# A change to a kernel

A Trainium2 kernel in Tile. Each change is traced through the code before it is run; then its result is given, and at the end why.

## The inputs

From the reference program:

~~~python
kernel_name = 'mk_macaron_d4_jaxref_r8_46a4c3'
~~~

The reference program's inputs, by name, type and shape:

~~~text
L0_attn_x: float32 [2, 1024, 128]
L0_attn_log_A: float32 [128]
L0_attn_B_w: float32 [128, 128]
L0_attn_B_b: float32 [128]
L0_attn_C_w: float32 [128, 128]
L0_attn_C_b: float32 [128]
L0_ffn_cn_w1: float32 [128, 128]
L0_ffn_cn_b1: float32 [128]
L0_ffn_cn_w2: float32 [128, 64]
L0_ffn_cn_b2: float32 [64]
L0_ffn_cn_w3: float32 [64, 32]
L0_ffn_cn_b3: float32 [32]
L0_ffn_cn_w4: float32 [32, 1]
L0_ffn_cn_b4: float32 [1]
L0_ffn_gc_w1: float32 [128, 64]
L0_ffn_gc_b1: float32 [64]
L0_ffn_gc_w2: float32 [64, 32]
L0_ffn_gc_b2: float32 [32]
L0_ffn_gc_w3: float32 [32, 1]
L0_ffn_gc_b3: float32 [1]
L0_ffn_adaptive_range: float32 [1]
L1_attn_Wq: float32 [128, 128]
L1_attn_bq: float32 [128]
L1_attn_Wk: float32 [128, 128]
L1_attn_bk: float32 [128]
L1_attn_Wv: float32 [128, 128]
L1_attn_bv: float32 [128]
L1_attn_Wo: float32 [128, 128]
L1_attn_bo: float32 [128]
L1_ffn_router_w: float32 [128, 8]
L1_ffn_up_w: float32 [7, 128, 512]
L1_ffn_gate_w: float32 [7, 128, 512]
L1_ffn_down_w: float32 [7, 512, 128]
L1_ffn_shared_up_w: float32 [128, 512]
L1_ffn_shared_gate_w: float32 [128, 512]
L1_ffn_shared_down_w: float32 [512, 128]
L2_attn_norm_w: float32 [128]
L2_attn_norm_b: float32 [128]
L2_attn_qkv_w: float32 [384, 128]
L2_attn_qkv_b: float32 [384]
L2_attn_proj_w: float32 [128, 128]
L2_attn_proj_b: float32 [128]
L2_ffn_w1_w: float32 [512, 128]
L2_ffn_w1_s: float32 [512]
L2_ffn_w2_w: float32 [512, 128]
L2_ffn_w2_s: float32 [512]
L2_ffn_h1_w: float32 [512, 512]
L2_ffn_h1_s: float32 [512]
L2_ffn_h2_w: float32 [512, 512]
L2_ffn_h2_s: float32 [512]
L2_ffn_w3_w: float32 [128, 512]
L2_ffn_w3_s: float32 [128]
L3_attn_norm1_w: float32 [128]
L3_attn_norm2_w: float32 [128]
L3_attn_g_wq: float32 [128, 128]
L3_attn_g_kv_down: float32 [128, 32]
L3_attn_g_k_up: float32 [32, 32]
L3_attn_g_v_up: float32 [32, 32]
L3_attn_g_wo: float32 [128, 128]
L3_attn_l_wq: float32 [128, 128]
L3_attn_l_wk: float32 [128, 32]
L3_attn_l_wv: float32 [128, 32]
L3_attn_l_wo: float32 [128, 128]
L3_ffn_Wg: float32 [128, 32]
L3_ffn_W1: float32 [32, 128, 64]
L3_ffn_W2: float32 [32, 64, 128]
L3_ffn_W3: float32 [32, 128, 64]
L3_ffn_Ws1: float32 [128, 128]
L3_ffn_Ws2: float32 [128, 128]
L3_ffn_Ws3: float32 [128, 128]
~~~

## The kernel

This version passes the check below. Parts that the changes do not touch are left out, as marked.

~~~python
from contextlib import ExitStack
import numpy as np
import concourse.bass as bass
import concourse.tile as tile
from concourse import bass_utils, mybir
from concourse.bass import ds, ts
F32 = mybir.dt.float32
F32R = mybir.dt.float32r
BF16 = mybir.dt.bfloat16
I32 = mybir.dt.int32
AF = mybir.ActivationFunctionType
ALU = mybir.AluOpType
# ... lines 13 to 15 left out
T = 2048
NT = 16
D = 128
CH = 4
LN_EPS = 1e-5
NB = 22
# ... lines 22 to 27 stand in the diff
    def add(self, name, a):
        a = np.asarray(a)
        if a.ndim == 1:
            a = a[:, None]
        self.at[name] = (self.n, a.shape[0], a.shape[1])
        self.parts.append(a)
        self.n += a.shape[1]
    def array(self):
        out = np.zeros((128, self.n), np.float32)
        for (o, r, c), a in zip(self.at.values(), self.parts):
            out[:r, o : o + c] = a
        return out
def rep(v, rows=128):
    return np.ascontiguousarray(np.broadcast_to(np.asarray(v).reshape(1, -1), (rows, np.asarray(v).size)))
def host_layout(i):
# ... lines 43 to 74 left out
    packs["pa"] = a
# ... lines 76 to 105 left out
    e.add("nb", f["L2_attn_norm_b"])
    e.add("wqk", f["L2_attn_qkv_w"][:256].T)
    e.add("bqk", rep(f["L2_attn_qkv_b"][:256]))
# ... lines 109 to 133 left out
    n.add("go", f["L3_attn_g_wo"])
    n.add("lqkv", np.concatenate([f["L3_attn_l_wq"][:, hq], f["L3_attn_l_wk"][:, hk], f["L3_attn_l_wv"]], axis=1))
    n.add("lo", f["L3_attn_l_wo"])
    for key, base in (("grope", 1000000.0), ("lrope", 10000.0)):
# ... lines 138 to 141 left out
        n.add(key, cs.reshape(8, 128, 16).transpose(1, 0, 2).reshape(128, 128))
# ... lines 143 to 147 left out
    def hid(w):
# ... lines 149 to 153 left out
    extra = {"ident": np.eye(128, dtype=np.float32), "l1up": cols(up), "l1gate": cols(gate), "l1down": hid(down)}
    extra["l2w"] = np.concatenate(
        [f["L2_ffn_w1_w"].T, f["L2_ffn_w2_w"].T]
        + [hid(np.ascontiguousarray(f[f"L2_ffn_{n}_w"].T)) for n in ("h1", "h2", "w3")],
        axis=1,
    )
    def pairs(w):
        return w.reshape(16, 2, 128, 64).transpose(2, 0, 3, 1).reshape(128, 2048)
    w1, w3 = pairs(f["L3_ffn_W1"]), pairs(f["L3_ffn_W3"])
    w2 = f["L3_ffn_W2"].reshape(16, 2, 64, 128).transpose(2, 1, 0, 3).reshape(128, 2048)
    parts = [w[:, 512 * g : 512 * g + 512] for g in range(4) for w in (w1, w3, w2)]
    extra["l3w"] = np.concatenate(parts + [f["L3_ffn_Ws1"], f["L3_ffn_Ws3"], f["L3_ffn_Ws2"]], axis=1)
    arrays = {n: p.array() for n, p in packs.items()}
# ... lines 167 to 172 stand in the diff
        self.const = self.pool("const", 1)
        self.st = self.pool("st", 4)
        self.lnp = self.pool("lnp", 1)
        self.uid = 0
        self.pool_copy = False
        self.side = self.l1cx = self.l2cx = self.l3cx = self.nacx = self.hl = self.akcx = None
        self.work, self.rest = "left", "right"
    def mark(self, label):
        pass
    def tp(self, name, bufs, **k):
        if k.get("space") is not DRAM:
# ... lines 184 to 187 left out
    def psum(self, shape=(128, 512), dt=F32, tag="ps", bufs=None):
        self.uid += 1
        bufs = self.ps_bufs if bufs is None else bufs
        return self.ps.tile(list(shape), dt, name=f"{tag}_{self.uid}", tag=tag, bufs=bufs)
    def t(self, pool, tag, shape, dt=F32, bufs=None):
        self.uid += 1
        k = {} if bufs is None else {"bufs": bufs}
        return pool.tile(list(shape), dt, name=f"{tag}_{self.uid}", tag=tag, **k)
    def load_pack(self, pool, name, engines=None):
# ... lines 197 to 199 left out
        def get(key):
            o, r, c = self.at[name][key]
            return tl[:r, o : o + c]
        return get
    def setup(self):
        nc = self.nc
        self.X = self.const.tile([128, NT, D], F32, name="X")
        xv = self.ins["x"].rearrange("(t p) d -> p t d", p=128)
        for c in range(CH):
            nc.scalar.dma_start(self.X[:, 4 * c : 4 * c + 4, :], xv[:, 4 * c : 4 * c + 4, :])
        self.ident = self.const.tile([128, 128], F32, name="ident")
        nc.sync.dma_start(self.ident, self.ins["ident"])
    def finish(self):
        ov = self.out.rearrange("(t p) d -> p t d", p=128)
        for c in range(CH):
            self.nc.sync.dma_start(ov[:, 4 * c : 4 * c + 4, :], self.X[:, 4 * c : 4 * c + 4, :])
    def rsqrt_steps(self, v, n, eps, mul=1.0):
        V = self.nc.vector
# ... lines 218 to 240 left out
    def all(self, steps):
        while True:
            try:
                next(steps)
# ... lines 245 to 248 left out
    def ln_steps(self, x, n, out):
        V = self.nc.vector
        st = self.t(self.st, "ln_st", [128, n, 6])
        mv = self.t(self.st, "ln_mv", [128, n, 2])
        for i in range(n):
            yield "V", 202, 0
            V.bn_stats(st[:, i, :], x[:, i, :])
        for i in range(n):
            yield "V", 75, 0
            V.bn_aggr(mv[:, i, :], st[:, i, :])
        r = yield from self.rsqrt_steps(mv[:, :, 1], n, LN_EPS)
        for i in range(n):
            yield "V", 256, 0
            V.tensor_scalar(out[:, i, :], x[:, i, :], mv[:, i, 0:1], r[:, i : i + 1], ALU.subtract, ALU.mult)
    def ln_tok(self, *a):
        self.all(self.ln_steps(*a))
    def timed(self, *streams, spare=()):
        free, now = {}, 0
        live = [[0, next(s, self), s, 0] for s in streams] + [[0, ("P", 0), s, 0] for s in spare]
        while True:
# ... lines 269 to 274 left out
            live = [r for r in live if r[1] is not self]
            if all(r[2] in spare for r in live):
                return
            at, _, i = min((max(r[0], free.get(r[1][0], 0)), r[3], i) for i, r in enumerate(live) if r[1] is not None)
            r = live[i]
            eng, took = r[1][:2]
# ... lines 281 to 290 left out
    def ln_T(self, c):
        y = self.t(self.lnp, "ln_y", [128, 4, D])
        self.ln_tok(self.X[:, 4 * c : 4 * c + 4, :], 4, y)
        return self.transposes(y, 4)
    def l0_prep(self, c):
        nc = self.nc
        A = self.A = self.load_pack(c, "pa")
# ... lines 298 to 305 left out
        sg = c.tile([128, 1], F32, name="l0_sg")
# ... lines 307 to 313 left out
    def l0_turned(self, P, b, k, engine="A", sums=None):
        c = 2 * b + k
        ln = self.t(P, f"ln{c}", [128, 4, D])
# ... lines 317 to 321 left out
        self.nc.scalar.activation(y, p, AF.Copy, accum_out=sums)
        return y
    def l0_ffn(self, P, b, k, sh):
        nc, A = self.nc, self.A
        mm = nc.tensor.matmul
        V, S = nc.vector, nc.scalar
# ... lines 328 to 335 left out
        for cyc in range(3):
            sw = tile("S", [128, 512])
# ... lines 338 to 345 left out
            if cyc == 0 and k == 1:
# ... lines 347 to 354 left out
                g1 = self.t(self.st, "l0_g1", [64, 1])
# ... lines 356 to 396 left out
            base = tile("ln", [128, 4, D]).rearrange("p t d -> p (t d)")
# ... lines 398 to 406 left out
        xs = self.X[:, 4 * c : 4 * c + 4, :].rearrange("p n f -> p (n f)")
        yield "V", 600
        V.scalar_tensor_tensor(xs, p, 0.5, xs, ALU.mult, ALU.add)
    def l0_attn(self, P, b, k, sh):
        nc, A = self.nc, self.A
        mm = nc.tensor.matmul
        c = 2 * b + k
        y = yield from self.l0_turned(P, b, k)
        xs = self.X[:, 4 * c : 4 * c + 4, :]
# ... lines 416 to 432 left out
        xs = xs.rearrange("p n f -> p (n f)")
        yield "V", 600
        nc.vector.tensor_tensor(xs, xs, q, ALU.add)
    def l0(self):
# ... lines 437 to 441 left out
        with self.tp("l0w", 1) as W, self.tp("l0", 1) as P:
# ... lines 443 to 452 left out
            def loads():
                for _ in pre:
                    yield "D", 5000
            E = mybir.EngineType
            with self.tc.manual_schedule(engines={E.PE, E.Activation, E.DVE}):
                self.timed(loads(), *(chunk(b, k) for b in range(2) for k in range(2)))
    def tick(self):
        if self.side is not None and next(self.side, self) is self:
            self.side = None
    def rush(self):
        while self.side is not None:
            self.tick()
# ... lines 465 to 468 left out
    def split(self, hi, lo, src, hi_eng, lo_eng):
        if hi_eng is self.nc.scalar:
            hi_eng.copy(hi, src)
        else:
            hi_eng.tensor_copy(hi, src)
        lo_eng.tensor_tensor(lo, src, hi.bitcast(F32), ALU.subtract)
    def mm3(self, out, wh, wl, xh, xl, start=True, stop=True):
        mm = self.nc.tensor.matmul
        mm(out, wh, xh, start=start, stop=False)
        mm(out, wh, xl, start=False, stop=False)
        mm(out, wl, xh, start=False, stop=stop)
# ... lines 480 to 482 left out
        P = self.l1cx.enter_context(self.tp("l1w", 1, side=side))
# ... lines 484 to 509 left out
        P = self.l1cx.enter_context(self.tp("l1w2", 1, side=side))
# ... lines 511 to 521 left out
    def l1_heads(self, side, keep=2):
        P = self.l1hP = self.l1cx.enter_context(self.tp("l1h", 1, side=side))
        self.lgs = P.tile([128, NT, 8], F32, name="lgs")
        self.hl, self.l1keep = {}, keep
    def l1_head(self, c, tiles=None):
        nc, P = self.nc, self.l1hP
        y, yt = tiles or (self.t(P, "y", [128, 4, D], bufs=1), self.t(P, "yt", [128, 512], bufs=1))
# ... lines 529 to 534 left out
        Q = P if c < self.l1keep else self.l1aP
        yh = Q.tile([128, 512], F32R, name=f"yh{c}")
        yl = Q.tile([128, 512], F32R, name=f"yl{c}")
# ... lines 538 to 547 left out
        self.hl[c] = yh, yl
    def l1_ffn(self, then=None):
        nc = self.nc
        mm = nc.tensor.matmul
        V = nc.vector
# ... lines 553 to 561 left out
        with ExitStack() as cx:
# ... lines 563 to 613 left out
                nb = P1.tile([128, 8], F32, name="nb")
                yield "V", 200
                V.tensor_reduce(nb, cmp, AX.X, ALU.add)
                end = P1.tile([128, 8], F32, name="end")
# ... lines 618 to 688 left out
                src = P1.tile([128, NB], I32, name="src")
# ... lines 690 to 697 left out
                be = P1.tile([1, NB, 7], F32, name="be")
# ... lines 699 to 783 left out
            def turn(j, r, h):
                hp = self.transposes(h, 4)
                ht = self.t(P, "ht", [128, 512])
                nc.scalar.copy(ht, hp)
                return j, r, ht
# ... lines 789 to 807 left out
            def loads():
                for _ in ups:
                    yield "D", 3000
            heads = [self.l1_head(c) for c in range(CH) if c not in hl]
            self.timed(loads(), *heads, route(), spare=(every,))
            got, hid, ready = [fetch(0), fetch(1)], [], []
# ... lines 814 to 850 left out
        P = self.akcx.enter_context(self.tp("ak", 1, side="right"))
# ... lines 852 to 856 left out
    def l1_attn(self):
        nc = self.nc
        mm = nc.tensor.matmul
        V, S = nc.vector, nc.scalar
        S1, S2, AV, PT, LAG = 3, 3, 1, 9, 116
        self.pool_copy = False
        with ExitStack() as cx:
# ... lines 864 to 879 left out
            sg = P1.tile([128, 8, 2, 4, 32], F32, name="stg")
# ... lines 881 to 887 left out
            def qkv(b):
                qk = self.t(P, "qk", [128, 8, 256])
                qks[b] = qk
                vp = vps[b]
                for c in range(2):
                    yp = self.ln_T(2 * b + c)
# ... lines 894 to 922 left out
            def prep(u, parts=1):
                b, g = u // 4, u % 4
                kp = kpads[u % 2]
                src = qks[b].rearrange("p t (w h d) -> p t w h d", w=2, d=8)[:, :, :, 4 * g : 4 * g + 4, :]
# ... lines 927 to 979 left out
            def pass2(u):
# ... lines 981 to 984 left out
                for a in range(2):
                    av = self.psum(tag="av", bufs=AV)
                    end = 512 * a + 512
# ... lines 988 to 1035 left out
            first = (n for u in range(8) for n in pass1(u))
# ... lines 1037 to 1039 left out
            ahead, last, done = (v for it in (q0, p0) for v in it), 0, 0
            while at2 < 8 * 144:
                if at1 < 8 * 144 and at1 - at2 < (30 if at2 < 40 else LAG):
                    u, at = at1 // 144, at1 % 144
                    if at1 == 40 or (at == 0 and u):
                        self.weave(ahead)
                        ahead, last, done = (prep(u + 1) if u < 7 else iter(())), at1, 0
# ... lines 1047 to 1050 left out
                    elif at1 - last >= (10 if done < 6 else 6) and (done < 6 or at > LAG + 8):
                        last = at1
# ... lines 1053 to 1071 left out
        V = self.nc.vector
# ... lines 1073 to 1084 left out
    def proj_tok(self, P, o, t0, w, bias=None, X=None):
# ... lines 1086 to 1088 left out
        nc.scalar.copy(oT, p)
        xs = (self.X if X is None else X)[:, t0 : t0 + 4, :]
        if bias is not None:
            nc.gpsimd.tensor_tensor(xs, xs, bias.unsqueeze(1).to_broadcast([128, 4, 128]), ALU.add)
# ... lines 1093 to 1095 left out
        xf = xs.rearrange("p n f -> p (n f)")
        nc.vector.tensor_tensor(xf, xf, q, ALU.add)
    def feat_out(self, P, yT, c, X=None):
        p = self.transposes(yT.rearrange("p (n f) -> p n f", f=128), 4)
        xs = (self.X if X is None else X)[:, 4 * c : 4 * c + 4, :].rearrange("p n f -> p (n f)")
        self.nc.vector.tensor_tensor(xs, xs, p, ALU.add)
    def l2_first(self, side):
        nc = self.nc
        self.l2cx = ExitStack()
        P = self.l2cx.enter_context(self.tp("l2w", 1, side=side))
        self.H = self.load_pack(P, "ph")
        self.E = self.load_pack(P, "pe")
        s3 = P.tile([128, 1], F32, name="l2s3")
        nc.gpsimd.tensor_scalar(s3, self.H("w3s"), 0.5, None, ALU.mult)
        self.l2s3 = s3
        self.w2 = P.tile([128, 5632], F32R, name="l2W")
        self.ne2 = P.tile([128, 11], F32, name="l2ne")
        self.lossy = P.tile([1, 1], I32, name="l2lossy")
        def steps():
            for i in range(11):
# ... lines 1116 to 1118 left out
                nc.scalar.copy(h, t)
                nc.vector.tensor_tensor(t, t, h.bitcast(F32), ALU.not_equal)
                nc.vector.tensor_reduce(self.ne2[:, i : i + 1], t, AX.X, ALU.max)
                yield
            m = P.tile([128, 1], F32, name="l2m")
            nc.vector.tensor_reduce(m, self.ne2, AX.X, ALU.max)
            p = self.psum()
            nc.tensor.transpose(p[0:1, 0:128], m, self.ident)
            n = P.tile([1, 1], F32, name="l2n")
            nc.vector.tensor_reduce(n, p[0:1, 0:128], AX.X, ALU.max)
            nc.vector.tensor_copy(self.lossy, n)
            yield
        return steps()
    def l2(self):
# ... lines 1133 to 1138 left out
        lossy = nc.values_load(
            self.lossy[0:1, 0:1], min_val=0, max_val=1, skip_runtime_bounds_check_because="the maximum of zeros and ones"
        )
        with self.tc.If(lossy == 0) as cmp:
# ... lines 1143 to 1147 left out
    def l2_arm(self, lossy):
        nc = self.nc
        V, S = nc.vector, nc.scalar
        H = self.H
        with ExitStack() as cx:
            WH, WL = self.w2, None
            if lossy:
                PW = cx.enter_context(self.tp("l2w2", 1, side="right"))
                WL = PW.tile([128, 5632], F32R, name="l2WL")
                for o in range(0, 5632, 512):
                    w = slice(o, o + 512)
                    t = self.t(PW, "t", [128, 512], bufs=2)
                    nc.sync.dma_start(t, self.ins["l2w"][:, w])
# ... lines 1161 to 1251 stand in the diff
        mm = nc.tensor.matmul
        def ps():
            return self.psum(tag="pa", bufs=2)
        hT = self.t(P, "hT", [128, 1024], bufs=1)
        sp = self.psum(tag="sp", bufs=1)
        for c in range(2):
# ... lines 1258 to 1317 stand in the diff
        P = self.l3P = self.l3cx.enter_context(self.tp("l3w", 1, side=side))
        self.M = self.load_pack(P, "pm")
        ltf = P.tile([128, 128], F32, name="ltf")
        nc.gpsimd.memset(ltf, 1.0)
        nc.gpsimd.affine_select(
# ... lines 1323 to 1331 left out
        self.gD = [dp.tile([32, 512], F32, name=f"gates{c}") for c in range(CH)]
        self.routed, self.w3 = {}, {}
# ... lines 1334 to 1337 left out
    def l3_steps(self, P, g):
        nc = self.nc
        H, L, n = self.w3[g]
        for o in range(0, 3 * n, 512):
            w = min(512, 3 * n - o)
            t = self.t(P, "ld", [128, 512], bufs=3)
            nc.sync.dma_start(t[:, :w], self.ins["l3w"][:, 1536 * g + o : 1536 * g + o + w])
            lo = nc.vector if o // 512 % 2 else nc.gpsimd
            self.split(H[:, o : o + w], L[:, o : o + w], t[:, :w], nc.scalar, lo)
            yield
    def l3_room(self, c):
        self.routed[c] = [self.t(self.l3P, f"y{x}", [128, 512], F32R, bufs=2) for x in "hl"]
    def l3_route(self, c, ps, P=None):
        nc, M, P = self.nc, self.M, P or self.l3P
        V, S = nc.vector, nc.scalar
# ... lines 1353 to 1367 stand in the diff
        l3 = lg[:, 0:128].rearrange("p (t e) -> p t e", e=32)
        def sm(tag, shape=(128, 4, 32), dt=F32):
            return self.t(P, tag, list(shape), dt, bufs=1)
# ... lines 1371 to 1420 stand in the diff
    def l3_ffn(self, then=iter(())):
        nc = self.nc
        V, S = nc.vector, nc.scalar
        mm = nc.tensor.matmul
        if not self.l3cx:
            self.l3_first("left")
            self.weave(self.l3_steps(self.l3P, 0))
        with ExitStack() as cx:
            PW = cx.enter_context(self.tp("l3w2", 1, side="left"))
            P = cx.enter_context(self.tp("l3b", 2, side="right"))
            for g in range(1, 5):
                self.l3_room3(PW, g)
            self.side = (v for g in range(1, 5) for v in self.l3_steps(PW, g))
            def weights(e, k):
                H, L, n = self.w3[e // 4]
                w = slice(n * k + 128 * (e % 4), n * k + 128 * (e % 4) + 128)
                return H[:, w], L[:, w]
            acc = {}
            gates = {}
            def gate(n):
                c, e = divmod(n, 17)
                if c < CH and e < 16:
# ... lines 1443 to 1445 left out
            def hidden(c, e):
                yh, yl = self.routed[c]
                h1 = self.psum(tag="h13", bufs=4)
                self.mm3(h1, *weights(e, 0), yh, yl)
                h3 = self.psum(tag="h13", bufs=4)
                self.mm3(h3, *weights(e, 1), yh, yl)
                sg = self.t(P, "sg", [128, 512], bufs=3)
                S.activation(sg, h1, AF.Silu)
                h = self.t(P, "h", [128, 512], bufs=3)
                if e < 16:
                    V.tensor_tensor(sg, sg, gates.pop(17 * c + e), ALU.mult)
                V.tensor_tensor(h, sg, h3, ALU.mult)
                hh = self.t(P, "hh", [128, 512], F32R, bufs=3)
                hl = self.t(P, "hl", [128, 512], F32R, bufs=3)
                self.split(hh, hl, h, S, nc.gpsimd)
                return c, e, hh, hl
            def result(c, e, hh, hl):
                if e == 0:
                    acc[c] = self.psum(tag="acc", bufs=1)
                self.mm3(acc[c], *weights(e, 2), hh, hl, start=(e == 0), stop=(e == 16))
                if e == 16:
                    yT = self.t(P, "yT", [128, 512], bufs=1)
                    S.activation(yT, acc[c], AF.Copy, scale=0.5)
# ... lines 1469 to 1475 stand in the diff
                gate(n)
            lag = []
            for c in range(CH):
                ahead = route(c + 1) if c + 1 < CH and c + 1 not in self.routed else iter(())
                for e in range(17):
                    lag.append(hidden(c, e))
                    gate(17 * c + e + GATES - 1)
                    if len(lag) > 2:
                        result(*lag.pop(0))
                    if e > 2:
                        next(ahead, None)
                    if e % 3 and 17 * c + e > 20:
                        next(then, None)
                    self.tick()
                for _ in ahead:
# ... lines 1491 to 1493 left out
            for _ in then:
# ... lines 1495 to 1497 left out
    def l3_attn_first(self, side):
        nc = self.nc
        V = nc.vector
        self.nacx = ExitStack()
        P = self.naP = self.nacx.enter_context(self.tp("na0", 1, side=side))
        N = self.N = self.load_pack(P, "pn")
        self.sg = P.tile([128, 4, 5, 4, 32], F32, name="sg")
        nc.gpsimd.memset(self.sg, 0.0)
        self.nb = [self.l3_batch(P, 0)]
# ... lines 1507 to 1514 left out
    def l3_batch(self, P, b):
        nc = self.nc
        R = P.tile([128, 8, D], F32, name=f"R{b}")
# ... lines 1518 to 1523 left out
    def l3_heads(self, n, b):
        nc, N, P, sg = self.nc, self.N, self.naP, self.sg
        V, S = nc.vector, nc.scalar
        mm = nc.tensor.matmul
        rope = N("lrope" if n else "grope").rearrange("p (t w d) -> p t w d", t=8, w=2)
        R, kp, vp, qs = self.nb[b]
        def tile(tag, shape):
            return self.t(P, tag, shape, bufs=1)
        for c in range(2):
            r4 = R[:, 4 * c : 4 * c + 4, :]
            if n == 0:
                self.ln_tok(self.X[:, 8 * b + 4 * c : 8 * b + 4 * c + 4, :], 4, r4)
# ... lines 1536 to 1546 left out
            a = tile("a", [128, 4, D])
            V.tensor_tensor(a, r4, rs.unsqueeze(2).to_broadcast([128, 4, D]), ALU.mult)
            yield
            yp = self.transposes(a, 4)
            y = tile("y", [128, 512])
            S.copy(y, yp)
            qk = tile("qk", [128, 4, 160])
            yield
            for i in range(4):
# ... lines 1556 to 1558 left out
                S.copy(vp[:, ti, 0:36].rearrange("p (h d) -> p h d", d=9)[:, :, 0:8], p[:, 160:192].rearrange("p (h d) -> p h d", d=8))
# ... lines 1560 to 1600 left out
    def l3_attn(self):
        nc = self.nc
        V, S = nc.vector, nc.scalar
        mm = nc.tensor.matmul
# ... lines 1605 to 1608 left out
        N = self.N
        with ExitStack() as cx:
# ... lines 1611 to 1626 left out
            def out(n, b, g, av, a):
                ot = ots[n, b]
                self.attn_half(P, av, ot[:, 4 * a : 4 * a + 4], g, V if n == 0 else S)
                if g == 3:
                    R = self.nb[b][0]
                    self.proj_tok(P, ot[:, 4 * a : 4 * a + 4, :], 4 * a, N("lo" if n else "go"), X=R)
                    if n:
                        t0 = 8 * b + 4 * a
                        xs = self.X[:, t0 : t0 + 4, :]
# ... lines 1636 to 1639 left out
            def whole(b, g):
                if g == 0:
                    ots[0, b] = self.t(P, "ot", [128, 8, 128])
                _, kp, _, qs = self.nb[b]
                for a in range(2):
                    av = self.psum(tag="av", bufs=AV)
                    end = 512 * a + 512
                    for kc in range(4 * a + 3, -1, -1):
                        n = min(end - 128 * kc, 512)
                        w = max(n, 256)
                        pts = []
                        for j in range(4):
                            p = self.psum(tag="s2", bufs=S2)
                            mm(p[:, 0:w], kp[:, g, 128 * kc : 128 * kc + 128], qs[:, j, end - w : end], start=True, stop=True)
                            pt = self.t(P, "pt", [128, 512], bufs=10)
                            S.activation(pt[:, 0:n], p[:, w - n : w], AF.Exp, scale=sc)
# ... lines 1656 to 1665 left out
                            pts.append(pt)
# ... lines 1667 to 1669 left out
                        owed.append(
# ... lines 1671 to 1674 left out
                    owed.append(lambda av=av, a=a: out(0, b, g, av, a))
            def near(b, g):
                if g == 0:
                    ots[1, b] = self.t(P, "ot", [128, 8, 128])
                _, kp, _, qs = self.nb[b]
                avs = {}
                for kc in range(7, -1, -1):
# ... lines 1682 to 1687 left out
                    for jj in range(2):
# ... lines 1689 to 1698 left out
                        S.activation(half, p.rearrange("p (w q) -> p w q", w=2)[:, :, o : o + n], AF.Exp, scale=sc)
# ... lines 1700 to 1706 left out
                    for a in (1, 0):
                        lo, hi = max(q0, 512 * a), min(512 * a + 512, q0 + n)
                        if lo < hi:
                            owed.append(
# ... lines 1711 to 1714 left out
                        if kc == 3 * a:
                            owed.append(lambda av=avs[a], a=a: out(1, b, g, av, a))
            def beside(main, it, every):
                for k, _ in enumerate(main):
                    if k % every == every - 1:
                        next(it, None)
                    self.tick()
                for _ in it:
                    pass
            S2, AV, KEEP = 4, 2, 2
            beside((v for g in range(4) for v in whole(0, g)), self.l3_heads(0, 1), 7)
            settle()
            beside((v for g in range(4) for v in whole(1, g)), self.l3_heads(1, 0), 7)
            settle()
            beside((v for g in range(4) for v in near(0, g)), self.l3_heads(1, 1), 2)
# ... lines 1730 to 1736 stand in the diff
        self.nacx.close()
        self.nacx = None
STAGES = ["l0", "l1_ffn", "l1_attn", "l1_ffn2", "l2", "l3_ffn1", "l3_attn", "l3_ffn"]
def build(tc, ins, out, at, stages=None):
    with ExitStack() as ctx:
        net = Net(tc, ctx, ins, out, at)
        net.setup()
        for s in STAGES if stages is None else stages:
            with net.tp("ps", 1, space=PSUM) as net.ps:
                net.ps_bufs = {"l1_attn": 1, "l2": 5, "l3_ffn": 3, "l3_ffn1": 3, "l3_attn": 2}.get(s, 8)
# ... lines 1747 to 1751 left out
def kernel(**inputs):
    import concourse.bacc as bacc
    from concourse.bass_utils import run_bass_kernel_spmd
    arrays, at = host_layout(inputs)
# ... lines 1756 to 1761 left out
    out = nc.dram_tensor("out_0_dram", (T, D), F32, kind="ExternalOutput").ap()
    with tile.TileContext(nc) as tc:
        build(tc, ins, out, at)
    r = run_bass_kernel_spmd(nc, [feeds], core_ids=[0])
    return r.results[0]["out_0_dram"].reshape(np.asarray(inputs["L0_attn_x"]).shape)
~~~

## The check

Each version is built for the chip and then run in the instruction-level simulator with its race detector on. The run must end, and the outputs must be finite and agree with the reference within bounds. A version can fail by a data race, a semaphore race, a deadlock, NaN or inf, wrong values, a read of memory that it has not written, or a refusal by the build. The simulator fills memory that was never written with NaN and refuses most reads of bytes that still belong to an earlier tile. Tile gives a tile its slot at its first write; tiles of one tag take their slots in the order in which the code first writes them, while other ready work may be reordered; a deadlock over slots is found when the kernel is built.

## Change 1, to the kernel above

~~~diff
--- before.py
+++ after.py
@@ -22,6 +22,7 @@
 LATENCY = 127
 START = 7700, 7700, 11700, 13700
 GATES = 4
+PAIRS = 14
 class Pack:
     def __init__(self):
         self.at, self.parts, self.n = {}, [], 0
@@ -167,6 +168,76 @@
     arrays.update(extra)
     arrays["x"] = f["L0_attn_x"].reshape(T, D)
     return arrays, {n: p.at for n, p in packs.items()}
+class Step:
+    def __init__(self, prio, after, eng=None, ns=0, fn=None, gen=None, take=(), give=()):
+        self.prio, self.after = prio, [a for a in after if a is not None]
+        self.eng, self.ns, self.fn, self.gen, self.take, self.give = eng, ns, fn, gen, take, give
+        self.at = self.end = None
+class Plan:
+    def __init__(self):
+        self.steps, self.prio = [], 0
+    def ring(self, size):
+        return {"size": size, "taken": []}
+    def buffer(self, ring):
+        return {"ring": ring, "readers": 0, "free": None}
+    def add(self, eng, ns, fn, after=(), take=(), give=(), prio=None):
+        for g in give:
+            g["readers"] += 1
+        self.steps.append(Step(self.prio if prio is None else prio, after, eng, ns, fn, None, take, give))
+        return self.steps[-1]
+    def chain(self, gen, after=(), prio=None):
+        self.steps.append(Step(self.prio if prio is None else prio, after, gen=gen))
+        return self.steps[-1]
+    def ready(self, s):
+        if s.at is None:
+            if any(a.end is None for a in s.after):
+                return None
+            s.at = max((a.end + LATENCY for a in s.after), default=0)
+            if s.gen:
+                self.go(s)
+        t = s.at
+        for g in s.take:
+            size, taken = g["ring"]["size"], g["ring"]["taken"]
+            if len(taken) >= size:
+                old = taken[len(taken) - size]["free"]
+                if old is None:
+                    return None
+                t = max(t, old)
+        return t
+    def go(self, s):
+        for n in s.gen:
+            if n is not None:
+                s.eng, s.ns = n[:2]
+                return
+        s.end = s.at
+    def run(self):
+        free = {}
+        while self.steps:
+            best = None
+            for s in self.steps:
+                t = self.ready(s)
+                if t is not None:
+                    key = max(t, free.get(s.eng, 0)), s.prio
+                    if best is None or key < best[0]:
+                        best = key, s
+            assert best is not None, "no step can be taken"
+            (t, _), s = best
+            if s.end is None:
+                end = free[s.eng] = t + s.ns
+                for g in s.take:
+                    g["ring"]["taken"].append(g)
+                if s.gen:
+                    s.at = end + LATENCY
+                    self.go(s)
+                else:
+                    s.fn()
+                    s.end = end
+                for g in s.give:
+                    g["readers"] -= 1
+                    if not g["readers"]:
+                        g["free"] = end
+            if s.end is not None:
+                self.steps.remove(s)
 class Net:
     def __init__(self, tc, ctx, ins, out, at):
         self.tc, self.nc, self.ctx, self.ins, self.out, self.at = tc, tc.nc, ctx, ins, out, at
@@ -1161,91 +1232,143 @@
                     nc.gpsimd.tensor_tensor(WL[:, w], t, WH[:, w].bitcast(F32), ALU.subtract)
             P = cx.enter_context(self.tp("l2b", 2 - lossy, side="left"))
             PA = cx.enter_context(self.tp("l2c", 2 - lossy, side="left"))
-            self.side = self.l3_steps(self.l3P, 0)
-            def hl(src):
-                h = self.t(P, "hh", [128, 512], F32R, bufs=10 - lossy)
-                l = self.t(P, "hl", [128, 512], F32R, bufs=10 - lossy)
-                self.split(h, l, src, V, V)
-                return h, l
-            def part(o, xs, off, stride, ks, n):
-                mm = nc.tensor.matmul
-                for k in ks:
-                    w = slice(off + k * stride, off + k * stride + 128)
-                    xh, xl = xs[k]
-                    mm(o, WH[:, w], xh, start=(k == 0), stop=False)
+            plan = Plan()
+            banks = plan.ring(self.ps_bufs)
+            pairs, fs, sgs = plan.ring(PAIRS - 5 * lossy), plan.ring(3), plan.ring(3)
+            mm = nc.tensor.matmul
+            def bank():
+                return plan.buffer(banks)
+            def take(g):
+                g["tile"] = self.psum()
+                return g["tile"]
+            def pair():
+                return plan.buffer(pairs)
+            def take_pair(g):
+                h, l = (self.t(P, f"h{x}", [128, 512], F32R, bufs=PAIRS - 5 * lossy) for x in "hl")
+                g["tile"] = h, l
+                return h
+            part_ns = 640 if lossy else 427
+            def part(g, x, w, first, last, after, **k):
+                def fn():
+                    o = take(g) if first else g["tile"]
+                    xh, xl = x["tile"]
+                    mm(o, WH[:, w], xh, start=first, stop=False)
                     if lossy:
                         mm(o, WL[:, w], xh, start=False, stop=False)
-                    mm(o, WH[:, w], xl, start=False, stop=(k == n - 1))
-            hid = {}
-            def first(m):
-                yp = self.ln_T(m % CH)
-                y = self.t(P, "y", [128, 512])
-                S.copy(y, yp)
-                xs = [hl(y)]
-                hid[m] = []
+                    mm(o, WH[:, w], xl, start=False, stop=last)
+                return plan.add("P", part_ns, fn, after, take=[g] if first else [], give=[x], **k)
+            def cut(x, f, src, after, give):
+                def fn():
+                    h, l = x["tile"]
+                    V.tensor_tensor(l, src(), h.bitcast(F32), ALU.subtract)
+                return plan.add("V", 600, fn, after, give=give)
+            turned = [None]
+            def col(w):
+                return slice(w, w + 128)
+            def first(m, after):
+                c, ln = m % CH, [None]
+                def norm():
+                    ln[0] = self.t(self.lnp, "ln_y", [128, 4, D])
+                    yield from self.ln_steps(self.X[:, 4 * c : 4 * c + 4, :], 4, ln[0])
+                n = plan.chain(norm(), [after, turned[-1]])
+                g, x = bank(), pair()
+                def turn():
+                    p = take(g)
+                    for i in range(4):
+                        nc.tensor.transpose(p[:, 128 * i : 128 * i + 128], ln[0][:, i, :], self.ident)
+                n = plan.add("P", 430, turn, [n], take=[g])
+                turned.append(n)
+                n = plan.add("A", 570, lambda: S.copy(take_pair(x), g["tile"]), [n], take=[x])
+                n = cut(x, None, lambda: g["tile"], [n], [g])
+                out = []
                 for o in range(4):
-                    g = self.psum()
-                    part(g, xs, 128 * o, 0, (0,), 1)
-                    u = self.psum()
-                    part(u, xs, 512 + 128 * o, 0, (0,), 1)
-                    sg = self.t(P, "sg", [128, 512])
-                    S.activation(sg, g, AF.Silu, scale=H("w1s")[:, o : o + 1])
-                    f = self.t(P, "f", [128, 512], bufs=3)
-                    V.scalar_tensor_tensor(f, u, H("w2s")[:, o : o + 1], sg, ALU.mult, ALU.mult)
-                    hid[m].append(hl(f))
-                    yield
-            def middle(m, nm, off):
-                hs, ns = hid[m], []
-                def end(g, o):
-                    f = self.t(P, "f", [128, 512], bufs=3)
-                    S.activation(f, g, AF.Gelu, scale=H(nm)[:, o : o + 1])
-                    ns.append(hl(f))
-                g0, g1 = self.psum(), self.psum()
-                for o, g in enumerate((g0, g1)):
-                    part(g, hs, off + 128 * o, 512, range(3), 4)
-                    yield
-                for o, g in enumerate((g0, g1)):
-                    part(g, hs, off + 128 * o, 512, (3,), 4)
-                    end(g, o)
-                for o in (2, 3):
-                    g = self.psum()
-                    part(g, hs, off + 128 * o, 512, range(4), 4)
-                    end(g, o)
-                    yield
-                hid[m] = ns
-            def last(m):
-                g = self.psum()
-                part(g, hid[m], 5120, 128, range(4), 4)
-                yo = self.t(P, "yo", [128, 512])
-                S.activation(yo, g, AF.Copy, scale=self.l2s3)
-                yield
-                self.feat_out(P, yo, m % CH)
-                yield
-            def ffns():
-                yield from first(0)
-                for m in range(2 * CH):
-                    yield from middle(m, "h1s", 1024)
-                    yield from middle(m, "h2s", 3072)
-                    if m + 1 < 2 * CH:
-                        yield from first(m + 1)
-                    yield from last(m)
+                    plan.prio += 1
+                    a, b = bank(), bank()
+                    na = part(a, x, col(128 * o), True, True, [n])
+                    nb = part(b, x, col(512 + 128 * o), True, True, [n])
+                    sg, f, y = plan.buffer(sgs), plan.buffer(fs), pair()
+                    def silu(sg=sg, a=a, o=o):
+                        sg["tile"] = self.t(P, "sg", [128, 512], bufs=3)
+                        S.activation(sg["tile"], a["tile"], AF.Tanh, scale=s1[:, o : o + 1])
+                    def gated(sg=sg, a=a):
+                        V.scalar_tensor_tensor(sg["tile"], sg["tile"], 1.0, a["tile"], ALU.add, ALU.mult)
+                    def product(sg=sg, b=b, f=f, o=o):
+                        f["tile"] = self.t(P, "f", [128, 512], bufs=3)
+                        V.scalar_tensor_tensor(f["tile"], b["tile"], s12[:, o : o + 1], sg["tile"], ALU.mult, ALU.mult)
+                    na = plan.add("A", 570, silu, [na], take=[sg])
+                    na = plan.add("V", 660, gated, [na], give=[a])
+                    na = plan.add("V", 660, product, [na, nb], take=[f], give=[b, sg])
+                    na = plan.add("A", 570, lambda y=y, f=f: S.copy(take_pair(y), f["tile"]), [na], take=[y])
+                    out.append((y, cut(y, f, lambda f=f: f["tile"], [na], [f])))
+                return out
+            def middle(hs, nm, off):
+                out = []
+                for o in range(4):
+                    plan.prio += 1
+                    g, n = bank(), None
+                    for k, (x, after) in enumerate(hs):
+                        n = part(g, x, col(off + 128 * o + 512 * k), k == 0, k == 3, [n, after])
+                    f, y = plan.buffer(fs), pair()
+                    def gelu(y=y, g=g, o=o):
+                        S.activation(take_pair(y), g["tile"], AF.Gelu, scale=H(nm)[:, o : o + 1])
+                    def again(f=f, g=g, o=o):
+                        f["tile"] = self.t(P, "f", [128, 512], bufs=3)
+                        S.activation(f["tile"], g["tile"], AF.Gelu, scale=H(nm)[:, o : o + 1])
+                    a = plan.add("A", 570, gelu, [n], take=[y], give=[g])
+                    a = plan.add("A", 570, again, [n, a], take=[f], give=[g])
+                    out.append((y, cut(y, f, lambda f=f: f["tile"], [a], [f])))
+                return out
+            def last(m, hs):
+                g, q, n = bank(), bank(), None
+                plan.prio += 1
+                for k, (x, after) in enumerate(hs):
+                    n = part(g, x, col(5120 + 128 * k), k == 0, k == 3, [n, after])
+                yo = [None]
+                def scaled():
+                    yo[0] = self.t(P, "yo", [128, 512])
+                    S.activation(yo[0], g["tile"], AF.Copy, scale=self.l2s3)
+                def turn():
+                    p = take(q)
+                    for i in range(4):
+                        nc.tensor.transpose(p[:, 128 * i : 128 * i + 128], yo[0][:, 128 * i : 128 * i + 128], self.ident)
+                def add():
+                    c = m % CH
+                    xs = self.X[:, 4 * c : 4 * c + 4, :].rearrange("p n f -> p (n f)")
+                    V.tensor_tensor(xs, xs, q["tile"], ALU.add)
+                n = plan.add("A", 570, scaled, [n], give=[g])
+                n = plan.add("P", 430, turn, [n], take=[q])
+                return plan.add("V", 600, add, [n], give=[q])
+            s1 = self.t(P, "s1", [128, 4])
+            V.tensor_scalar(s1, H("w1s"), 0.5, None, ALU.mult)
+            s12 = self.t(P, "s12", [128, 4])
+            V.tensor_tensor(s12, s1, H("w2s"), ALU.mult)
             def pa():
                 return self.psum(tag="pa", bufs=2)
-            others = {
-                32: self.l2_attn(PA, 0),
-                60: self.l2_attn(PA, 1),
-                74: self.l3_route(0, pa, PA),
-                90: self.l3_route(1, pa, PA),
-            }
-            live = []
-            for n, _ in enumerate(ffns()):
-                if n in others:
-                    live.append(others[n])
-                while live and next(live[0], self) is self:
-                    live.pop(0)
-                self.tick()
-            assert not live
-            self.rush()
+            def loads():
+                for _ in self.l3_steps(self.l3P, 0):
+                    yield "A", 570
+            plan.chain(loads(), prio=1000)
+            ended, attn, route, hs = {}, {}, None, {}
+            for m in range(2 * CH):
+                for k in (m, m + 1):
+                    if k in hs or k == 2 * CH:
+                        continue
+                    plan.prio = 100 * m + (25 if k > m else 0)
+                    hs[k] = first(k, attn[k // 2 - 2] if k >= CH else None)
+                plan.prio = 100 * m + 20
+                x = middle(hs[m], "h1s", 1024)
+                plan.prio += 10
+                x = middle(x, "h2s", 3072)
+                plan.prio += 10
+                n = last(m, x)
+                if m < CH and m % 2:
+                    attn[m // 2] = plan.chain(self.l2_attn(PA, m // 2), [n, prev], prio=100 * m + 250)
+                if CH <= m < CH + 2:
+                    route = plan.chain(self.l3_route(m - CH, pa, PA), [n, route, attn[1]], prio=100 * m + 350)
+                prev = n
+            E = mybir.EngineType
+            with self.tc.manual_schedule(engines={E.PE, E.Activation, E.DVE}):
+                plan.run()
     def l2_attn(self, P, b):
         nc, E = self.nc, self.E
         V, S = nc.vector, nc.scalar
@@ -1258,60 +1381,72 @@
             t0 = 8 * b + 4 * c
             xs = self.X[:, t0 : t0 + 4, :]
             u = self.t(P, "u", [128, 4, D])
-            self.ln_tok(xs, 4, u)
-            yield
+            yield from self.ln_steps(xs, 4, u)
             w = self.t(P, "w", [128, 4, D])
-            self.ln_tok(u, 4, w)
+            yield from self.ln_steps(u, 4, w)
             nc.gpsimd.tensor_tensor(xs, xs, u, ALU.add)
-            yield
+            yield "P", 430
             p = ps()
             for i in range(4):
                 nc.tensor.transpose(p[:, i * 128 : i * 128 + 128], w[:, i, :], self.ident)
+            yield "V", 600
             V.tensor_scalar(hT[:, 512 * c : 512 * c + 512], p, E("nw"), E("nb"), ALU.mult, ALU.add)
-            yield
-            for i in range(4):
-                p = ps()
-                mm(p[:, 0:256], hT[:, 512 * c + 128 * i : 512 * c + 128 * i + 128], E("wqk"), start=True, stop=True)
-                qk = self.t(P, "qk", [128, 256], bufs=3)
-                V.tensor_tensor(qk, p[:, 0:256], E("bqk"), ALU.add)
-                if i % 2:
-                    yield
-                n = 4 * c + i
-                mm(sp[:, 0:128], qk[:, 0:128], qk[:, 128:256], start=(n == 0), stop=(n == 7))
-        yield
+            qk = {}
+            for i in range(5):
+                if i < 4:
+                    yield "P", 427, 0
+                    p = ps()
+                    mm(p[:, 0:256], hT[:, 512 * c + 128 * i : 512 * c + 128 * i + 128], E("wqk"), start=True, stop=True)
+                if i > 0:
+                    yield "P", 214, 0
+                    n = 4 * c + i - 1
+                    mm(sp[:, 0:128], qk[i - 1][:, 0:128], qk[i - 1][:, 128:256], start=(n == 0), stop=(n == 7))
+                if i < 4:
+                    yield "V", 330
+                    qk[i] = self.t(P, "qk", [128, 256], bufs=3)
+                    V.tensor_tensor(qk[i], p[:, 0:256], E("bqk"), ALU.add)
         mx = self.t(self.st, "l2mx", [128, 1])
+        yield "V", 200
         V.tensor_reduce(mx, sp[:, 0:128], AX.X, ALU.max)
         nm = self.t(self.st, "l2nm", [128, 1])
+        yield "V", 75
         V.tensor_scalar(nm, mx, -1.0 / 32, None, ALU.mult)
         ex = self.t(P, "ex", [128, 128])
         sm = self.t(self.st, "l2sm", [128, 1])
+        yield "A", 250
         S.activation(ex, sp[:, 0:128], AF.Exp, bias=nm, scale=1.0 / 32, accum_out=sm)
+        yield "V", 75
         V.reciprocal(sm, sm)
+        yield "V", 200
         V.tensor_scalar(ex, ex, sm, None, ALU.mult)
-        yield
+        yield "P", 214
         p = ps()
         mm(p[:, 0:128], ex, E("wp"), start=True, stop=True)
         G = self.t(P, "G", [128, 128])
+        yield "V", 200
         V.tensor_copy(G, p[:, 0:128])
-        yield
+        yield "P", 214
         p = ps()
         mm(p[:, 0:128], E("wv"), G, start=True, stop=True)
         W = self.t(P, "W", [128, 128])
+        yield "V", 200
         V.tensor_copy(W, p[:, 0:128])
+        yield "P", 214
         p = ps()
         mm(p[:, 0:128], E("bv"), G, start=True, stop=True)
         bb = self.t(P, "bb", [128, 128])
+        yield "V", 200
         V.tensor_tensor(bb, p[:, 0:128], E("bp"), ALU.add)
-        yield
         for c in range(2):
             xs = self.X[:, 8 * b + 4 * c : 8 * b + 4 * c + 4, :]
             nc.gpsimd.tensor_tensor(xs, xs, bb.unsqueeze(1).to_broadcast([128, 4, 128]), ALU.add)
+            yield "P", 860
             q = ps()
             for i in range(4):
                 mm(q[:, 128 * i : 128 * i + 128], hT[:, 512 * c + 128 * i : 512 * c + 128 * i + 128], W, start=True, stop=True)
             xf = xs.rearrange("p n f -> p (n f)")
+            yield "V", 600
             V.tensor_tensor(xf, xf, q, ALU.add)
-            yield
     def l3_first(self, side):
         nc = self.nc
         self.l3cx = ExitStack()
@@ -1353,15 +1488,22 @@
         mm = nc.tensor.matmul
         cnt = self.cnt
         yt = self.t(P, "yt", [128, 4, D], bufs=1)
-        self.ln_tok(self.X[:, 4 * c : 4 * c + 4, :], 4, yt)
-        yield
+        yield from self.ln_steps(self.X[:, 4 * c : 4 * c + 4, :], 4, yt)
+        yield None
+        yield "P", 430
         p = ps()
         for i in range(4):
             nc.tensor.transpose(p[:, i * 128 : i * 128 + 128], yt[:, i, :], self.ident)
+        yield "A", 570
         y = self.t(P, "y", [128, 512], bufs=1)
         S.copy(y, p)
-        self.split(*self.routed[c], y, V, V)
-        yield
+        yield "V", 330
+        yh, yl = self.routed[c]
+        V.tensor_copy(yh, y)
+        yield "V", 600
+        V.tensor_tensor(yl, y, yh.bitcast(F32), ALU.subtract)
+        yield None
+        yield "P", 220
         lg = ps()
         for i in range(4):
             mm(lg[:, 32 * i : 32 * i + 32], y[:, 128 * i : 128 * i + 128], M("wg"), start=True, stop=True)
@@ -1371,50 +1513,70 @@
         def bc(a):
             return a.unsqueeze(2).to_broadcast([128, 4, 32])
         mx = sm("mx", (128, 4))
+        yield "V", 200
         V.tensor_reduce(mx, l3, AX.X, ALU.max)
         pr = sm("pr")
+        yield "V", 200
         V.tensor_tensor(pr, l3, bc(mx), ALU.subtract)
+        yield "A", 250
         S.activation(pr, pr, AF.Exp)
-        yield
+        yield None
         sums = sm("sums", (128, 4))
+        yield "V", 200
         V.tensor_reduce(sums, pr, AX.X, ALU.add)
+        yield "V", 75
         V.reciprocal(sums, sums)
+        yield "V", 200
         V.tensor_tensor(pr, pr, bc(sums), ALU.mult)
         top = sm("top", (128, 4, 8))
+        yield "V", 400
         for i in range(4):
             V.max(top[:, i, :], pr[:, i, :])
-        yield
+        yield None
         gt, eq, inc = sm("gt"), sm("eq"), sm("inc")
         v4 = top[:, :, 3:4].to_broadcast([128, 4, 32])
+        yield "V", 200
         V.tensor_tensor(gt, pr, v4, ALU.is_gt)
+        yield "V", 200
         V.tensor_tensor(eq, pr, v4, ALU.is_equal)
         cg = sm("cg", (128, 4))
+        yield "V", 200
         V.tensor_reduce(cg, gt, AX.X, ALU.add)
+        yield "V", 330
         V.tensor_tensor_scan(
             inc.rearrange("p t e -> p (t e)"), M("seg"), eq.rearrange("p t e -> p (t e)"), 0.0, ALU.mult, ALU.add
         )
-        yield
+        yield None
+        yield "V", 200
         V.tensor_tensor(inc, inc, bc(cg), ALU.add)
+        yield "V", 200
         V.scalar_tensor_tensor(eq, inc, 4.0, eq, ALU.is_le, ALU.mult)
         mk = sm("mk", dt=BF16)
+        yield "V", 200
         V.tensor_tensor(mk, gt, eq, ALU.add)
+        yield "V", 400
         for i in range(4):
             n = 4 * c + i
             V.tensor_tensor(cnt[:, n + 1, :], cnt[:, n, :], mk[:, i, :], ALU.add)
-        yield
+        yield None
+        yield "P", 110
         rk = ps()
         mm(rk[:, 0:128], self.lt3, mk.rearrange("p t e -> p (t e)"), start=True, stop=False)
         mm(rk[:, 0:128], self.on3, cnt[:, 4 * c : 4 * c + 4, :].rearrange("p t e -> p (t e)"), start=False, stop=True)
+        yield "V", 200
         V.tensor_tensor(pr, pr, mk, ALU.mult)
+        yield "V", 200
         V.scalar_tensor_tensor(pr, rk[:, 0:128].rearrange("p (t e) -> p t e", e=32), 1024.0, pr, ALU.is_lt, ALU.mult)
-        yield
+        yield None
+        yield "P", 430
         wp = ps()
         for i in range(4):
             nc.tensor.transpose(wp[:32, 128 * i : 128 * i + 128], pr[:, i, :], self.ident)
         wT = self.t(P, "wT", [32, 512], bufs=1)
+        yield "V", 330
         V.tensor_copy(wT, wp[:32, :])
         nc.sync.dma_start(self.gD[c], wT)
-        yield
+        yield None
     def l3_ffn1(self):
         self.l3_attn_first("right")
         self.l3_ffn(self.l3_heads(0, 0))
@@ -1469,7 +1631,7 @@
                     self.feat_out(P, yT, c)
             def route(c):
                 self.l3_room(c)
-                return self.l3_route(c, self.psum)
+                return (v for v in self.l3_route(c, self.psum) if v is None)
             if 0 not in self.routed:
                 self.weave(route(0))
             for n in range(GATES - 1):
@@ -1730,7 +1892,7 @@
             settle()
             for c in range(2):
                 self.l3_room(c)
-            routes = (v for c in range(2) for v in self.l3_route(c, self.psum))
+            routes = (v for c in range(2) for v in self.l3_route(c, self.psum) if v is None)
             beside((v for g in range(4) for v in near(1, g)), routes, 3)
             settle()
             self.rush()
~~~

### Trace

1. Hunks in order:
   - `PAIRS = 14` is added.
   - `Step` and `Plan` are added: a list scheduler on paper, with FIFO rings.
   - `l2_arm` is rewritten. Tags `hh`/`hl` go from 10 to 14 buffers (9 when lossy), `sg` and `f` have 3, `y` goes, and `s1`/`s12` are new. Tag `ps` has 5 banks, `pa` 2 and `sp` 1.
   - `l2_attn` yields a (engine, ns) before each instruction.
   - `l3_route` does the same, with `None` at the old stops.
   - Two callers of `l3_route` keep only the `None` values.

2. Does `Plan` emit an instruction in the slot it was booked for? A generator yields `("V", 200)`; `run` books V, then `go` resumes it and so emits the instruction after that yield. Three-element yields of `ln_steps` are cut by `n[:2]`. `None` is skipped in `go`. Text before the first yield runs in `ready`. In `l2_attn` that is only `tile()` calls, so no engine order is disturbed. In `loads` a DMA and a split come out there, each after its own producer. This holds.

3. Arithmetic of the gate. The old value was `silu(w1s*a) * w2s*b`. The new one computes t = tanh(0.5·w1s·a), then (t+1)·a, then b·(0.5·w1s·w2s)·that. Since silu(z) = 0.5·z·(1+tanh(z/2)), the product is the same. `gated` has one PSUM input (`a`) and `product` one (`b`), which suits the Trainium skill's page "PSUM — Partial Sum Buffer": VectorE may take at most one tensor input from PSUM. `s1` and `s12` are written before `plan.run()`. The values agree.

4. Late binding in closures. `silu`, `gated`, `product`, `gelu` and `again` bind loop values as defaults, `part` and `cut` bind by parameters, and `turn` in `first` uses names of one call. No stale variable turns up.

5. Readers of each buffer. Bank `a` is given by `gated`, after `silu`; bank `b` by `product`; the middle bank by both `gelu` and `again`. The turned bank is given by `cut`, after the copy. x of `first` has 8 readers and each hidden pair 16 (4 outputs × one use each gives 4 per pair in a middle), so the corrected count is 4 readers per middle pair. All are counted in `add` before the run. `ln_y`, one buffer, is guarded by `turned[-1]`. No early reuse.

6. Can consumers hold all 5 banks while a producer lacks one? For m = 0 the takes are turn, a0, b0, a1, b1, then a2 once the turned bank is free, and so on. `middle` at prio 21 takes a bank when y[0] exists; at equal times first(0) at prio 1 to 4 goes before it. h1 groups (21 to 24) likewise go before h2 (35 to 38). For pairs, one unit keeps 4 + 4 and the next input 5, 13 of 14. In the lossy arm 9 is tight, but the order of priorities tends to put the next inputs before h2. Nothing decisive comes from this.

7. X order. first(4) and first(5) wait for `attn[0]`; first(6) and first(7) for `attn[1]`. `attn[0]` waits for last(1) and last(0). `route` waits for its own last, the earlier route and `attn[1]`. Chunk 0 is thus normed, added to, attended and added to in the old order.

8. Are the two attention chains ordered with each other? The line is `attn[m // 2] = plan.chain(self.l2_attn(PA, m // 2), [n, prev], prio=100 * m + 250)`. For m = 1 the list is last(1), last(0); for m = 3 it is last(3), last(2). `attn[0]` is not in the second list, and last(3) does not depend on it. The removed driver ran `live[0]` to its end before the next one, so that serialisation went with the block.

9. What do the two share? `hT = self.t(P, "hT", [128, 1024], bufs=1)` and `sp = self.psum(tag="sp", bufs=1)`. `hT` is read until the last `mm(q..., hT..., W)` of its chain. These tags are in no ring of `Plan`, so `run` does not see their slots.

10. Do the chains overlap by the plan's own figures? One `ln_steps` has 4 of 202, 4 of 75, 4 of 256 ns, plus unseen rsqrt steps, each step adding 127: about 5 µs. A chunk has two of them, then a turn, then four rounds of roughly 427 + 214 + 330 + 3·127 = 1.35 µs: near 17 µs. Two chunks and the tail come to about 40 µs with engines free. Between last(1) and last(3) PE has about two middles twice (64·427 ns), two lasts, and part of first(3): 31 to 36 µs at full use. `attn[0]` has prio 350, behind m = 2 and m = 3 (200 to 349), so its roughly 110 short steps also wait on V and PE. It is then likely unfinished when last(3) ends.

11. The chain of batch 1 begins there and reaches its `tensor_scalar(hT...)` after two norms and a turn, about 11 µs. Batch 0, with some 20 µs likely left, still needs its `hT`. Emission under `manual_schedule` holds DVE, PE and Activation to the plan's order. The new write of `hT` would need the slot that batch 0 frees only with matmuls placed later, and these depend on DVE instructions placed behind that write. That is a cycle over a slot. Lower use of PE would lengthen the m = 2 and 3 span and could make the overlap vanish, so the cycle rests on the timing estimate.

12. The remaining edits. `sp` accumulates n = 0..7 with `qk[i - 1]` written one round before its read. `l3_route` has the same eight `None` stops as before, and `tensor_copy` plus subtract replaces `split`. The non-lossy growth is 16 KiB of pairs plus 2 of `sg` less 4 of `y`; the total cannot be formed from the printed lines.

13. Weighing: arithmetic, readers and X order hold. The place met first is the build of `l2_arm`, where two unordered attention chains share the single slots `hT` and `sp`. A deadlock over slots is the forecast, likely rather than certain, since no printed line orders the chains and the estimate of overlap is close.

Verdict before the run: it deadlocks (chance of passing: 46 in 100).

### Result

The version deadlocked.

~~~text
DeadlockException: Deadlock detected!
Tile hT_2900_10317 (needed by I-10438, InstTensorScalarPtr from kernel.py::1393) is waiting for a slot of tag 'hT' of pool 'l2c' (bufs=1); all of that tag's slots are held by hT_2788_9923.
If the tiles on a line above must be live at the same time, raise bufs= for their tag or give some of them another tag.
  line 1925, in kernel: with tile.TileContext(nc) as tc:
~~~

## Trying a fix

Steps 8 to 11 found it. The waiting `hT_2900_10317`, needed by I-10438 at line 1393, the `V.tensor_scalar(hT...)`, is batch 1's; `hT_2788_9923` is batch 0's, holding the one slot of tag `hT` in `l2c`. The second chain has to wait for the first, as the removed driver made it.

~~~diff
--- before.py
+++ after.py
@@ -1363,5 +1363,5 @@
                 n = last(m, x)
                 if m < CH and m % 2:
-                    attn[m // 2] = plan.chain(self.l2_attn(PA, m // 2), [n, prev], prio=100 * m + 250)
+                    attn[m // 2] = plan.chain(self.l2_attn(PA, m // 2), [n, prev, attn.get(m // 2 - 1)], prio=100 * m + 250)
                 if CH <= m < CH + 2:
                     route = plan.chain(self.l3_route(m - CH, pa, PA), [n, route, attn[1]], prio=100 * m + 350)
~~~

With `attn[0]` in the list of `attn[1]`, every reader of the first `hT` and `sp` is placed before the second chain starts; the routes already wait for `attn[1]`. `Step` drops the `None` of the first batch. No dependency cycle arises, since `attn[0]` needs only `last(0)` and `last(1)`. No space is added. The order does change, so an unringed tag such as `yo`, or an unprinted one in `st`, could still show a second deadlock. Chance of passing: 82 in 100.

The patched version passed the check.

The run confirms that the build ends and the check passes; the patched version was not run on a chip. The patch cures the fault and gives up only the overlap of the two attention chains. Two slots for `hT` alone would leave `sp` single, and tags `ps`, `pa` and `sp` already take 5, 2 and 1 banks, all 8. No deadlock over `yo` or a tag of `st` appeared.

## Why change 1 failed

Where a planner fixes the order on several engines, streams that together can hold more tiles of a tag than it has slots must have those slots counted, or be kept apart in the order. `Plan` counts only its rings, and `manual_schedule` keeps PE, Activation and DVE in the planned order, so a wait for a slot can stand ahead of the work that frees it. Before the change, `live` was driven one generator at a time, which kept the chains apart.

On a chip. The build stops while the instructions are being ordered, so no program exists and nothing reaches a chip.

The trace in hindsight. The forecast was right, and by the real cause. Steps 8 and 9 decided it, and step 11 named the very instruction. Step 10 recounts: 64 parts of 427 ns are 27.3 µs, and one chain is near 40 µs.

Step 5's "each hidden pair 16" is false, and only partly mended there: 4 readers for pairs that `middle` reads, 1 for pairs that `last` reads.

Step 1's "before each instruction" is too strong: the GpSimd adds of `l2_attn` have no yield, and four transposes share one. Step 2's "This holds" misses that `loads` books Activation alone, while `lo = nc.vector if o // 512 % 2 else nc.gpsimd` puts the subtract of an odd block on DVE without a booking; that plays no part in this failure.

The overlap in steps 10 and 11 rested on an estimate, with only an allowance for the unprinted lines of `rsqrt_steps`; the result settles that the chains overlap in the plan. The doubt in step 6 about 9 pairs when lossy is settled for the build by the patched version, which keeps them, if the left-out lines of `l2` build the lossy arm. Step 12's space total stayed unformed; the patched version builds.

To carry over. When a serial driver of generators is replaced by a planner that fixes engine order, check each tag the generators share, those with one slot first: either its slots suffice for all the tiles that can be live at once, or the planner counts them, or the order, by an `after` edge for instance, puts the tile that needs a slot again behind the last use of the tile that holds it.
